# A change to a kernel

A Trainium2 kernel in raw Bass. Each change is traced through the code before it is run; then its result is given, and at the end why.

## The inputs

From the reference program:

~~~python
kernel_name = 'mk_seq_postln_d1_jaxref_r4_b56138'
_drawn_inputs = setup_inputs
def setup_inputs(seed: int=0):
    np.random.seed(seed)
    _w = jnp.asarray
    def _L0_attn_setup():
        import jax, jax.numpy as jnp
        import numpy as np
        import math
        D_MODEL = 512
        NUM_HEADS = 16
        HEAD_DIM = D_MODEL // NUM_HEADS
        key = jax.random.key(seed)
        k_x, k_wqkv, k_bqkv, k_wo, k_bo = jax.random.split(key, 5)
        B, S = (2, 512)
        scale = 1.0 / math.sqrt(D_MODEL)
        return {'x': jax.random.normal(k_x, (B, S, D_MODEL), dtype=jnp.float32), 'w_qkv': jax.random.normal(k_wqkv, (3 * D_MODEL, D_MODEL), dtype=jnp.float32) * scale, 'b_qkv': jax.random.normal(k_bqkv, (3 * D_MODEL,), dtype=jnp.float32) * 0.01, 'w_out': jax.random.normal(k_wo, (D_MODEL, D_MODEL), dtype=jnp.float32) * scale, 'b_out': jax.random.normal(k_bo, (D_MODEL,), dtype=jnp.float32) * 0.01}
    _L0_attn_in = _L0_attn_setup()
    def _L0_ffn_setup():
        import jax, jax.numpy as jnp
        import numpy as np
        ZERO_POINT = 128.0
        def _dequant(wq, scale):
            return (wq.astype(jnp.float32) - ZERO_POINT) * scale[:, None]
        key = jax.random.key(seed)
        ks = jax.random.split(key, 7)
        H, I = (512, 2048)
        B, S = (2, 512)
        hidden_state = jax.random.normal(ks[0], (B, S, H), dtype=jnp.float32)
        gate_w = jax.random.randint(ks[1], (I, H), 0, 64, dtype=jnp.int32)
        up_w = jax.random.randint(ks[2], (I, H), 0, 64, dtype=jnp.int32)
        down_w = jax.random.randint(ks[3], (H, I), 0, 64, dtype=jnp.int32)
        gate_scale = jax.random.uniform(ks[4], (I,), dtype=jnp.float32) * 0.02
        up_scale = jax.random.uniform(ks[5], (I,), dtype=jnp.float32) * 0.02
        down_scale = jax.random.uniform(ks[6], (H,), dtype=jnp.float32) * 0.02
        return {'hidden_state': hidden_state, 'gate_w': gate_w, 'gate_scale': gate_scale, 'up_w': up_w, 'up_scale': up_scale, 'down_w': down_w, 'down_scale': down_scale}
    _L0_ffn_in = _L0_ffn_setup()
    _d = {'L0_attn_x': _L0_attn_in['x'], 'L0_attn_w_qkv': _L0_attn_in['w_qkv'], 'L0_attn_b_qkv': _L0_attn_in['b_qkv'], 'L0_attn_w_out': _L0_attn_in['w_out'], 'L0_attn_b_out': _L0_attn_in['b_out'], 'L0_ffn_gate_w': _L0_ffn_in['gate_w'], 'L0_ffn_gate_scale': _L0_ffn_in['gate_scale'], 'L0_ffn_up_w': _L0_ffn_in['up_w'], 'L0_ffn_up_scale': _L0_ffn_in['up_scale'], 'L0_ffn_down_w': _L0_ffn_in['down_w'], 'L0_ffn_down_scale': _L0_ffn_in['down_scale']}
    _x0 = _d['L0_attn_x']
    _d['L0_attn_x'] = jax.random.normal(jax.random.fold_in(jax.random.key(seed), 1), (4, 512, 512), dtype=_x0.dtype)
    del _x0
    return _d
def setup_inputs(seed=0):
    import zlib
    import numpy as np
    out = dict(_drawn_inputs(seed))
    spreads = {}
    factors = {}
    for name, (base, spread) in spreads.items():
        noise = np.random.default_rng([zlib.crc32(name.encode()), seed]).standard_normal(out[name].shape)
        drawn = base * np.exp(spread * noise) if base else spread * noise
        out[name] = jnp.asarray(drawn.astype(out[name].dtype))
    for name, factor in factors.items():
        out[name] = (out[name] * factor).astype(out[name].dtype)
    return out
~~~

## The kernel

This version passes the check below. Parts that the changes do not touch are left out, as marked.

~~~python
import concourse.bass as bass
from concourse import mybir
from contextlib import ExitStack
from itertools import chain
def postln_block_kernel(nc: bass.Bass, x, w_qkv, b_qkv, w_out, b_out, gate_w, gate_scale, up_w, up_scale,
                        down_w, down_scale, out):
    F32, F32R, I32, U32 = mybir.dt.float32, mybir.dt.float32r, mybir.dt.int32, mybir.dt.uint32
    BF16 = mybir.dt.bfloat16
    ALU, ACT = mybir.AluOpType, mybir.ActivationFunctionType
    P = 128
    B, S, D = x.shape
    HD = 32
    H = D // HD
    I = gate_w.shape[0]
    ND = D // P
    NT = S // P
    NI = I // P
    HG = P // HD
    NG = H // HG
    NE = 3 * D
    QH = NT // 2
    GROUPS = B * NG
    SCALE = float(HD) ** -0.5
    EPS = 1e-5
    ZERO_POINT = 128.0
    EXACT = 257
    FLOOR = -3.0e38
    TPR = 4
    STEPS = 16
    SCORE_STEPS = {0: (0, (2,)), 3: (0, (3,)), 8: (1, (0, 1))}
    PER_GROUP = len(SCORE_STEPS)
    MAX_STEPS = {0: (0, 2, (0, 1, 2, 3)), 3: (0, 3, (0, 1)), 4: (0, 3, (2, 3)),
                 8: (1, 0, (0, 1, 2, 3)), 9: (1, 1, (0, 1)), 10: (1, 1, (2, 3))}
    EXP_STEPS = {1: (0, 2, (0, 1)), 2: (0, 2, (2, 3)), 4: (0, 3, (0, 1)), 5: (0, 3, (2, 3)),
                 9: (1, 0, (0, 1)), 10: (1, 0, (2, 3)), 11: (1, 1, (0, 1)), 13: (1, 1, (2, 3))}
    def tasks_of(hf):
        pairs = [(hf, kb, heads, (QH * hf, QH * hf + 1)) for kb in range(QH * hf + 1) for heads in ((0, 1), (2, 3))]
        return pairs + [(hf, QH * hf + 1, tuple(range(HG)), (QH * hf + 1,))]
    TASKS = tasks_of(0) + tasks_of(1)
    BLOCKS = len(TASKS)
    TASK_STEPS = [0, 0, 2, 8, 8, 10, 10, 12, 12, 15]
    PRODUCTS = [(0, 1), (2,), (3, 4), (5, 6), (7, 8), (9,)]
# ... lines 43 to 49 stand in the diff
    W_STEPS = {(0, 4): 8, (0, 7): 9, (1, 2): 12, (1, 4): 10, (1, 7): 11, (1, 9): 13, (1, 13): 14, (2, 2): 15}
    W_ORDER = list(range(8)) + [W_STEPS[at] for at in sorted(W_STEPS)]
    def w_tile(kind, n):
        return W_TILES.index((kind, n))
    def w_row(i):
        kind, n = W_TILES[i]
        return "qkvo".index(kind) * D + n * P
# ... lines 57 to 62 stand in the diff
        if G == 0:
            return [("v", 0, t) for t in range(NT)], EVEN
# ... lines 65 to 91 stand in the diff
        for n, job in enumerate(jobs):
            step = next(s for s in range(STEPS) if sum(counts[:s + 1]) >= MM * (n + 1))
# ... lines 94 to 105 stand in the diff
            self.busy[job] = i
        def end(self, job):
            self.now += 1
            self.ended[self.busy.pop(job)] = self.now
        def whole(self, *jobs):
            for job in jobs:
                self.start(job)
                self.end(job)
        def part(self, jobs, done, count):
            for n in range(done, done + count):
                if n % MM == 0:
                    self.start(jobs[n // MM])
                if n % MM == MM - 1:
                    self.end(jobs[n // MM])
    banks = Banks()
    banks.whole(("x", 0, 0), ("w", 0), ("x", 0, 1), ("x", 0, 2), ("x", 0, 3), ("w", 1), ("q", 0), ("k", 0), ("w", 2),
# ... lines 122 to 127 stand in the diff
                banks.whole(("x", G // NG + 1, t))
            if (G, s) in W_STEPS:
                banks.whole(("w", W_STEPS[G, s]))
# ... lines 131 to 141 stand in the diff
    up_short = nc.dram_tensor("up_short", (I, D), BF16, kind="Internal").ap()
    down_short = nc.dram_tensor("down_short", (D, I), BF16, kind="Internal").ap()
    x_v = x.rearrange("b (t p) d -> b p t d", p=P)
    y1_v = y1_dram.rearrange("(b t p) d -> b p t d", p=P, t=NT)
    out_v = out.rearrange("b (t p) d -> b p t d", p=P)
    assert NI // TPR == B
    scan_v = [w.rearrange("(r t p) c -> r p t c", p=P, t=TPR) for w in (gate_w, up_w)] + [
        down_w.rearrange("(t p) (r c) -> r p t c", p=P, c=TPR * P)]
    gate_v = gate_w.rearrange("(i p) d -> i p d", p=P)
    up_v = up_w.rearrange("(i p) d -> i p d", p=P)
    down_v = down_w.rearrange("(t p) (r c) -> r t p c", p=P, c=TPR * P)
    FIRST_PIECES = [("g", 0), ("u", 0), ("g", 1), ("u", 1), ("d", 0, 0), ("d", 0, 1)]
    def pieces_at(i, short=False):
        first = [("d", 0, 2), ("d", 0, 3)] if i == 0 else []
        ahead = [("g", i + 2), ("u", i + 2)] if i + 2 < NI else []
        r, t = i // TPR + 1, i % TPR
        if r == NI // TPR:
            return first + ahead + [("y", t)]
        if short:
            return first + ahead + ([("d", r, 2 * t - NT), ("d", r, 2 * t - NT + 1)] if t >= QH else [])
        return first + ahead + [("d", r, t)]
    PIECES = FIRST_PIECES + [p for i in range(NI) for p in pieces_at(i)]
    WEIGHTS = [p for p in PIECES if p[0] != "y"]
    SHORT_PIECES = FIRST_PIECES + [p for i in range(NI) for p in pieces_at(i, True)]
    SHORT_WEIGHTS = [p for p in SHORT_PIECES if p[0] != "y"]
    INTS = 2
# ... lines 168 to 173 left out
    TURNS = list(range(9)) + [("y", 0)] + list(range(9, 12)) + [("y", 2)] + list(range(12, NI))
    LOADS = len(scan_v) * B
# ... lines 176 to 181 left out
    with ctx:
        def sb(name, shape, dt=F32, where=ctx):
            return where.enter_context(nc.sbuf_tensor(name, shape, dt))
        def sem(name):
            return ctx.enter_context(nc.semaphore(name))
# ... lines 187 to 206 left out
        attT_hi[1] = sb("attT_hi1", [P, NG, S], F32R, att)
        attT_lo[1] = sb("attT_lo1", [P, NG, S], F32R, att)
        v_tok[1] = sb("v_tok1", [P, NT, D], F32, att)
        scan_buf = sb("scan_buf", [P, NT, D], F32, att)
        attT_hi[0] = sb("attT_hi0", [P, NG, S], F32R, att)
        attT_lo[0] = sb("attT_lo0", [P, NG, S], F32R, att)
# ... lines 213 to 218 left out
        neg_max = sb("neg_max", [P, NT, HG], F32, att)
        row_sum = sb("row_sum", [P, NT, HG], F32, att)
        inv_sum = sb("inv_sum", [P, NT, HG], F32, att)
        sb("level_inverse", [P, LEVEL_INVERSE], F32, att)
        inv_wide = sb("inv_wide", [P, NT, HG, HD], F32, att)
# ... lines 224 to 226 left out
        bias_qk = sb("bias_qk", [P, 2 * NG], F32, att)
# ... lines 228 to 231 left out
        probs = [sb(f"probs{qb}", [P, HG, P_WIDTH[qb]], F32, att) for qb in range(NT)]
        probsT = sb("probsT", [P, SLOTS, HG * P], F32, att)
        att.close()
        ffn = ExitStack()
        hid_hi = sb("hid_hi", [P, HIDS, S], F32R, ffn)
# ... lines 237 to 241 left out
        d_scaled = sb("d_scaled", [P, NT, D], F32, ffn)
        kept = ExitStack()
        hid_hi_more = sb("hid_hi_more", [P, KEPT_FIRST - MORE_FIRST, S], F32R, kept)
        hid_lo_more = sb("hid_lo_more", [P, KEPT_FIRST - MORE_FIRST, S], F32R, kept)
        kept.close()
        stage_0 = sb("stage_0", [P, 3, ND, TPR * P], BF16, ffn)
        stage_1 = sb("stage_1", [P, 3, ND, TPR * P], BF16, ffn)
        stage = [stage_0, stage_1, stage_2, stage_0]
        w_int = sb("w_int", [P, INTS, D], I32, ffn)
        d_scale = sb("d_scale", [P, D], F32, ffn)
        g_scale = sb("g_scale", [P, NI], F32, ffn)
        u_scale = sb("u_scale", [P, NI], F32, ffn)
        SPARE = D - 2 * NI
        sb("spare", [P, SPARE], F32, ffn)
        gateT = sb("gateT", [P, ND, I], F32R, ffn)
        upT = sb("upT", [P, ND, I], F32R, ffn)
        downT = sb("downT", [P, NI, D], F32R, ffn)
        silu = sb("silu", [P, 2, S], F32, ffn)
        hid = sb("hid", [P, 2, S], F32, ffn)
        w_shift = sb("w_shift", [P, SHIFTS, D], F32, ffn)
        ffn.close()
        raw = ExitStack()
        sb("ahead_of_weights", [P, 2 * HIDS * S + ND * S + (NT + INTS + 1) * D + 3 * ND * TPR * P + 2 * NI + SPARE], F32, raw)
        gateT_wide = sb("gateT_wide", [P, ND, I], F32, raw)
        upT_wide = sb("upT_wide", [P, ND, I], F32, raw)
        downT_wide = sb("downT_wide", [P, NI, D], F32, raw)
# ... lines 268 to 274 stand in the diff
        pool_step = sem("pool_step")
        act_warm = sem("act_warm")
        bias_qk_loaded = sem("bias_qk_loaded")
        bias_v_loaded = sem("bias_v_loaded")
        bias_o_loaded = sem("bias_o_loaded")
        x_first = [sem(f"x_first{t}") for t in range(NT)]
        w_loaded = [sem(f"w_loaded{i}") for i in range(NW)]
        w_hi_done = sem("w_hi_done")
# ... lines 283 to 290 stand in the diff
        exp_done = sem("exp_done")
        inv_done = sem("inv_done")
        inv_widened = sem("inv_widened")
        pv_full = sem("pv_full")
        normed = sem("normed")
        att_hi_done = sem("att_hi_done")
        att_ready = sem("att_ready")
        stat_done = sem("stat_done")
        mv_done = sem("mv_done")
        var_done = sem("var_done")
        rstd_done = sem("rstd_done")
        y1_done = sem("y1_done")
        y1_stored = sem("y1_stored")
        third_stored = sem("third_stored")
        scan_loaded = sem("scan_loaded")
        scanned = sem("scanned")
        scan_rows_done = sem("scan_rows_done")
        scan_top_done = sem("scan_top_done")
        scan_done = sem("scan_done")
        scales_loaded = sem("scales_loaded")
        fw_loaded = [sem(f"fw_loaded{i}") for i in range(INTS)]
        fw_shifted = sem("fw_shifted")
        short_ready = [sem(f"short_ready{r}") for r in range(CHUNKS)]
        staged = [[sem(f"staged_{kind}{r}") for r in range(CHUNKS)] for kind in "gud"]
        piece_full = sem("piece_full")
# ... lines 316 to 325 left out
        hid_done = sem("hid_done")
        hid_hi_done = sem("hid_hi_done")
        hid_ready = sem("hid_ready")
        down_full = sem("down_full")
        d_done = sem("d_done")
        z2_done = sem("z2_done")
        stat2_done = sem("stat2_done")
        mv2_done = sem("mv2_done")
        var2_done = sem("var2_done")
        rstd2_done = sem("rstd2_done")
        out_done = sem("out_done")
        out_stored = sem("out_stored")
        def wait_alone(eng, sem, value):
            value = eng.to_reg(value) if not isinstance(value, int) else value
            eng.wait_ge(consts_ready, 1)
            eng.wait_ge(sem, value)
        def turns_of(ahead):
            return TURNS if ahead else list(range(NI))
        def piece_place(piece, weights):
            gateT, upT, downT = weights
            kind, n = piece[:2]
            if kind == "g":
                return gateT[:, :, n * P:(n + 1) * P]
            if kind == "u":
                return upT[:, :, n * P:(n + 1) * P]
            if kind == "d":
# ... lines 352 to 358 stand in the diff
            return hid_hi[:, i % HIDS, :], hid_lo[:, i % HIDS, :]
        def full_by(n, weights):
            return n + 1 if weights is wide_weights else sum(piece[0] == "y" for piece in PIECES[:n + 1])
        def piece_evicted(piece, order=WEIGHTS):
            if piece[0] == "y":
                return yT_kept, piece[1] + 1
            return fw_placed, order.index(piece) + 1
        def wait_full(eng, *job):
            i, n = PLACE[job]
            eng.wait_ge(work_full[i], n + 1)
        def wait_drained(eng, *job):
            i, n = PLACE[job]
            eng.wait_ge(work_drained[i], n + 1)
        def bank_of(*job):
            return work[PLACE[job][0]]
        def drained_of(*job):
            return work_drained[PLACE[job][0]]
        def evict_task(eng, G, i, copy):
            wait_full(eng, "t", G, i)
            copy(probsT[:, (G * BLOCKS + i) % SLOTS, :], bank_of("t", G, i)[:, :]).then_inc(drained_of("t", G, i), 1)
        def residual(b):
            return scan_buf if b == LAST else z_tok
        block = ctx.enter_context(nc.Block())
        @block.sync
        def _(sp):
# ... lines 384 to 404 left out
            def load_x_ahead(b):
                for t in range(NT):
                    wait_full(sp, "x", b - 1, t)
                if b < B:
# ... lines 409 to 436 left out
            for G in range(GROUPS):
                b, g = divmod(G, NG)
                if SCAN_FIRST <= G < SCAN_FIRST + LOADS:
                    load_scan(G - SCAN_FIRST)
                if g == 2 and b == LAST:
                    sp.wait_ge(scanned, LOADS * PER_SCAN)
                    sp.dma_start(scan_buf[:, :, :], x_v[b]).then_inc(z_loaded, 16)
                if g == 2 and b + 2 <= B:
                    load_x_ahead(b + 2)
                if g == 3 and b > 0:
                    if b == LAST:
                        wait_full(sp, "o", LAST - 1, NT - 1)
# ... lines 449 to 453 left out
            for j in range(HG):
                sp.wait_ge(score_full[j], GROUPS * PER_GROUP)
# ... lines 456 to 459 left out
            for t in range(NT):
                wait_full(sp, "x", B, t)
            sp.dma_start(x_tok[:, :, :], y1_v[1]).then_inc(y_loaded, 16)
            load_short(1)
            for t in range(NT):
                wait_drained(sp, "o", B - 1, t)
# ... lines 466 to 471 left out
            store_y1(B - 1)
            sp.wait_ge(third_stored, 16 * NT)
            sp.wait_ge(y1_stored, 16 * (B - 1) * NT)
# ... lines 475 to 479 left out
            def ffn_batch(b, ahead):
                if ahead:
# ... lines 482 to 486 left out
            with sp.Fori(1, B - 1) as b:
                ffn_batch(b, True)
            ffn_batch(B - 1, False)
            store_out(B - 1)
            sp.wait_ge(out_stored, 16 * B * NT)
        @block.gpsimd
        def _(pool):
# ... lines 494 to 512 left out
            def att_lo(G):
                b, g = divmod(G, NG)
# ... lines 515 to 517 left out
            def widen_inverse(G):
                wait_alone(pool, inv_done, 2 * (G + 1))
                nc.gpsimd.tensor_copy(inv_wide[:, :, :, :], inv_sum[:, :, :].unsqueeze(3).broadcast_to(
                    (P, NT, HG, HD))).then_inc(inv_widened, 1)
# ... lines 522 to 536 left out
            def store_third():
                for t in range(NT):
                    pool.wait_ge(y1_done, (LAST - 1) * NT + t + 1)
                    nc.gpsimd.dma_start(y1_v[LAST - 1][:, t, :], z_tok[:, t, :]).then_inc(third_stored, 16)
# ... lines 541 to 545 left out
            for G in range(GROUPS):
                b, g = divmod(G, NG)
                if G > 0:
                    att_lo(G - 1)
                if g == 2 and b == LAST:
                    add_bias(LAST)
                if G == GROUPS - 1:
# ... lines 553 to 562 left out
            att_lo(GROUPS - 1)
            for t in range(NT):
                apply_norm(B - 1, t)
            for j in range(HG):
                pool.wait_ge(score_full[j], GROUPS * PER_GROUP)
# ... lines 568 to 574 left out
            with pool.Fori(0, B - 1) as b:
                root(b, var2_done, rstd2_done)
            for t in range(NT):
                pool.wait_ge(var2_done, B + t)
                nc.gpsimd.tensor_tensor(ln_rstd[:, t:t + 1], ln_var[:, t:t + 1], half_power[:, t:t + 1],
                                        ALU.pow).then_inc(rstd2_done, 1)
                if t < QH:
                    pool.wait_ge(rstd2_done, LAST + t + 1)
# ... lines 583 to 585 left out
        def _(act):
# ... lines 587 to 598 left out
            def exponential(G, qb, j):
                act.wait_ge(max_done, (G * NT + qb) * HG + j + 1)
# ... lines 601 to 607 left out
            def att_hi(G):
                b, g = divmod(G, NG)
# ... lines 610 to 625 left out
            for j in range(HG):
# ... lines 627 to 629 left out
            for j in range(HG):
# ... lines 631 to 633 left out
            for G in range(GROUPS):
                b, g = divmod(G, NG)
                for s in range(STEPS):
                    for t in x_at(G, s):
                        x_hi(b + 1, t)
                    if s in EXP_STEPS:
                        ahead, qb, heads = EXP_STEPS[s]
                        for j in heads if G + ahead < GROUPS else ():
                            exponential(G + ahead, qb, j)
# ... lines 643 to 654 left out
            att_hi(GROUPS - 1)
# ... lines 656 to 688 left out
            def gate_out(b, i, bank):
                act.wait_ge(gate_full, b * NI + i + 1)
                nc.scalar.activation(silu[:, i % 2, :], bank[:, :], ACT.Silu,
                                     scale=g_scale[:, i:i + 1]).then_inc(silu_done, 1)
            def hidden_hi(b, i):
                act.wait_ge(hid_done, b * NI + i + 1)
# ... lines 695 to 700 left out
            def first_batch(weights):
                for n in range(len(FIRST_PIECES)):
                    if n == 0:
                        wait_full(act, "k", GROUPS - 1)
                    if FIRST_PIECES[n] == ("d", 0, 0):
                        wait_full(act, "o", B - 1, NT - 1)
                        act.wait_ge(res_ready, B)
# ... lines 708 to 710 left out
                for i in range(NI):
# ... lines 712 to 719 left out
                    count = len(pieces_at(i, weights is exact_weights))
                    for m in range(early, count):
                        evict_piece(n + m, weights)
                    n += count
# ... lines 724 to 731 left out
            def ffn_batch(b, ahead):
                turns = turns_of(ahead)
# ... lines 734 to 742 left out
                if ahead:
                    for c in range(ND):
                        y_hi(b, c)
            with act.Fori(1, B - 1) as b:
                ffn_batch(b, True)
            ffn_batch(B - 1, False)
        @block.vector
        def _(dve):
# ... lines 751 to 763 left out
            def queries_or_keys(kind, G):
                wait_full(dve, kind, G)
                chunk = "qk".index(kind) * NG + G % NG
                nc.vector.tensor_scalar((q_sb, k_sb)["qk".index(kind)][G % 2][:, :], bank_of(kind, G)[:, :],
                                        bias_qk[:, chunk:chunk + 1], None, ALU.add).then_inc(drained_of(kind, G), 1)
            def values(b, t):
                wait_full(dve, "v", b, t)
                nc.vector.tensor_tensor(v_tok[b % 2][:, t, :], bank_of("v", b, t)[:, :], bias_v[:, :],
                                        ALU.add).then_inc(drained_of("v", b, t), 1)
            def tile_max(G, qb, j):
# ... lines 774 to 776 left out
                nc.vector.tensor_tensor_reduce(
                    out=probs[qb][:, j, :], in0=score[j][:, first:first + w], in1=causal[:, S - w:S], scale=-SCALE, scalar=-FLOOR,
                    op0=ALU.add, op1=ALU.min, accum_out=neg_max[:, qb, j:j + 1]).then_inc(max_done, 1)
            def inverse_sum(G, hf):
                qbs = slice(QH * hf, QH * (hf + 1))
                dve.wait_ge(exp_done, (G * NT + QH * (hf + 1)) * HG)
                nc.vector.reciprocal(inv_sum[:, qbs, :], row_sum[:, qbs, :]).then_inc(inv_done, 1)
            def normalise(G):
                wait_drained(dve, "r", G)
                dve.wait_ge(pv_full, G + 1)
                nc.vector.tensor_tensor(attT[:, :], pv_acc[:, :], attT[:, :], ALU.mult).then_inc(normed, 1)
# ... lines 788 to 798 left out
            def outputs(b, t):
                wait_full(dve, "o", b, t)
                if t == 0:
                    dve.wait_ge(res_ready, b + 1)
                    if b == LAST:
# ... lines 804 to 809 left out
            def take(job):
                if job[0] in "qk":
                    queries_or_keys(*job)
                if job[0] == "v":
                    values(*job[1:])
                if job[0] == "o":
                    outputs(*job[1:])
# ... lines 817 to 827 left out
            for qb in range(QH):
                for j in range(HG):
# ... lines 830 to 837 left out
            for G in range(GROUPS):
                b, g = divmod(G, NG)
                if G == GROUPS - 1:
                    dve.wait_ge(scanned, LOADS * PER_SCAN)
                    nc.vector.tensor_reduce(scan_rows[:, :], scan_sums[:, :], mybir.AxisListType.X, ALU.max).then_inc(scan_rows_done, 1)
                for s in range(STEPS):
                    for job in ENDED.get(G * STEPS + s, []):
                        take(job)
                    if s in MAX_STEPS:
                        ahead, qb, heads = MAX_STEPS[s]
                        for j in heads if G + ahead < GROUPS else ():
                            tile_max(G + ahead, qb, j)
# ... lines 850 to 862 left out
                    for job in ENDED.get(G * STEPS + s, []):
                        if job[0] == "o":
                            output_statistics(*job[1:])
                    if g == 2 and s == 9 and b > 0:
                        variance(b - 1, mv_done, var_done)
            normalise(GROUPS - 1)
            for t in range(NT):
                outputs(B - 1, t)
                output_statistics(B - 1, t)
            def hidden(b, i, bank):
                dve.wait_ge(up_full, b * NI + i + 1)
                dve.wait_ge(silu_done, b * NI + i + 1)
                nc.vector.scalar_tensor_tensor(out=hid[:, i % 2, :], in0=bank[:, :], scalar=u_scale[:, i:i + 1],
                                               in1=silu[:, i % 2, :], op0=ALU.mult, op1=ALU.mult).then_inc(hid_done, 1)
# ... lines 877 to 884 left out
            def drain_down(b, t):
                dve.wait_ge(down_full, LAST * NI + t + 1 if isinstance(b, int) and b == LAST else (b + 1) * NI)
# ... lines 887 to 902 left out
            variance(B - 1, mv_done, var_done)
# ... lines 904 to 909 left out
            def ffn_batch(b, ahead):
                steps = finish(b - 1)
                for n, i in enumerate(turns_of(ahead)):
                    if not isinstance(i, tuple):
                        hidden(b, i, up_acc[n % 2])
                        next(steps, None)
                if ahead:
                    y_lo(b)
                    for t in range(NT):
                        drain_down(b, t)
            with dve.Fori(1, B - 1) as b:
                ffn_batch(b, True)
            ffn_batch(B - 1, False)
            dve.wait_ge(r_loaded, LAST * 16 + 16)
            for t in range(NT):
                drain_down(LAST, t)
                add_residual(LAST, t)
                dve.wait_ge(mv2_done, LAST * NT + t + 1)
                nc.vector.tensor_scalar(ln_var[:, t:t + 1], ln_mv[:, t, 1:2], EPS, None, ALU.add).then_inc(var2_done, 1)
            dve.wait_ge(out_done, LAST * NT + QH)
            for t in range(QH, NT):
                apply_norm(LAST + t, t, rstd2_done, out_done)
        @block.tensor
        def _(pe):
            pe.wait_ge(consts_ready, 1)
            def bank_for(*job):
# ... lines 936 to 942 stand in the diff
                pe.wait_ge(w_loaded[i], 16)
                acc = bank_for("w", i)
                for c in range(ND):
                    last = nc.tensor.transpose(acc[:, c * P:(c + 1) * P], w_stage[:, i, c * P:(c + 1) * P], ident[:, :])
                last.then_inc(full_of("w", i), 1)
            def transpose_x(b, t):
                if b == 0:
                    pe.wait_ge(x_first[t], 16)
                elif t == 0:
                    pe.wait_ge(x_loaded, b * 16)
                acc = bank_for("x", b, t)
                for c in range(ND):
                    last = nc.tensor.transpose(acc[:, c * P:(c + 1) * P], x_tok[:, t, c * P:(c + 1) * P], ident[:, :])
                last.then_inc(full_of("x", b, t), 1)
            def project(kind, G):
                b, g = divmod(G, NG)
                if g == 0 and kind == "q" and b > 0:
                    for t in range(NT):
                        wait_drained(pe, "x", b, t)
                if b == 0 and G > 0:
                    wait_drained(pe, "w", w_tile(kind, g))
                acc = bank_for(kind, G)
                e = slice(w_row(w_tile(kind, g)), w_row(w_tile(kind, g)) + P)
                terms = [(wT_hi, xT_hi), (wT_lo, xT_hi), (wT_hi, xT_lo)]
                order = ([(c, n) for n in range(3) for c in range(ND)] if G == 0 else
                         [(c, n) for c in range(ND) for n in range(3)])
                for at, (c, n) in enumerate(order):
# ... lines 970 to 977 left out
                                wait_drained(pe, "x", 0, t)
                    w, xT = terms[n]
                    last = nc.tensor.matmul(acc[:, :], w[:, c, e], xT[:, c, :], start=at == 0, stop=at == MM - 1)
                    if at == MM - 1:
                        last.then_inc(full_of(kind, G), 1)
                    yield
            def project_values(b, t):
                wait_drained(pe, "x", b, t)
                if b == 0 and t == 0:
                    for n in range(NT):
                        wait_drained(pe, "w", w_tile("v", n))
                acc = bank_for("v", b, t)
                tok = slice(t * P, (t + 1) * P)
                for c in range(ND):
                    for n, (a, w) in enumerate(((xT_hi, wT_hi), (xT_hi, wT_lo), (xT_lo, wT_hi))):
                        last = nc.tensor.matmul(acc[:, :], a[:, c, tok], w[:, c, 2 * D:3 * D], start=c == 0 and n == 0,
                                                stop=c == ND - 1 and n == 2)
                        if c == ND - 1 and n == 2:
                            last.then_inc(full_of("v", b, t), 1)
                        yield
            def project_out(b, t):
                if b == 0 and t == 0:
                    for n in range(ND):
                        wait_drained(pe, "w", w_tile("o", n))
                acc = bank_for("o", b, t)
# ... lines 1003 to 1009 stand in the diff
                                                stop=c == NG - 1 and n == 2)
                        if c == NG - 1 and n == 2:
                            last.then_inc(full_of("o", b, t), 1)
                        yield
            def products(job):
                if job[0] in "qk":
                    return project(*job)
                return project_values(*job[1:]) if job[0] == "v" else project_out(*job[1:])
            def scores(G, qbs):
                if qbs[0] == 0:
                    wait_drained(pe, "q", G)
                    wait_drained(pe, "k", G)
                if G > 0 or qbs[0] > 0:
                    pe.wait_ge(max_done, (G * NT + qbs[0]) * HG)
                first = 0
                for qb in qbs:
                    w = P_WIDTH[qb]
                    for j in range(HG):
                        rows = slice(j * HD, (j + 1) * HD)
                        last = nc.tensor.matmul(score[j][:, first:first + w], q_sb[G % 2][rows, qb * P:(qb + 1) * P],
                                                k_sb[G % 2][rows, 0:w], start=True, stop=True)
                        if qb == qbs[-1]:
                            last.then_inc(score_full[j], 1)
                    first += w
            def transpose_task(G, i):
                hf, kb, heads, qbs = TASKS[i]
                if i == 0 or TASKS[i - 1][0] != hf:
                    pe.wait_ge(exp_done, (G * NT + QH * hf + 1) * HG + HG // 2)
                elif i == 1 or TASKS[i - 2][0] != hf:
                    pe.wait_ge(exp_done, (G * NT + QH * hf + 2) * HG)
                acc = bank_for("t", G, i)
                blocks = [(j, qb) for j in heads for qb in qbs]
# ... lines 1042 to 1045 left out
            def weighted_values(G, m):
                b, g = divmod(G, NG)
                if m == 0 and G > 0:
                    pe.wait_ge(normed, G)
                hf, kb, _, qbs = TASKS[PRODUCTS[m][0]]
# ... lines 1051 to 1056 left out
                for j in range(HG):
                    i = next(i for i in PRODUCTS[m] if j in TASKS[i][2])
                    first_col = TASKS[i][2].index(j) * w
                    h = g * HG + j
                    last = nc.tensor.matmul(pv_acc[j * HD:(j + 1) * HD, q], v_tok[b % 2][:, kb, h * HD:(h + 1) * HD],
# ... lines 1062 to 1076 left out
            transpose_x(0, 3)
            transpose_weights(1)
            for kind in "qk":
                for _ in project(kind, 0):
                    pass
            transpose_weights(2)
            transpose_weights(3)
            scores(0, (0, 1))
            for n, kind in enumerate("qk"):
                for _ in project(kind, 1):
                    pass
                transpose_weights(2 * n + 4)
                transpose_weights(2 * n + 5)
            outs = [project_out(B - 1, t) for t in range(NT)]
            for G in range(GROUPS):
                b, g = divmod(G, NG)
                jobs, counts = FILLING[G]
                between_tasks = chain(*(products(job) for job in jobs))
                for s in range(STEPS):
                    for m in products_at(STEPS) if s == 0 and G > 0 else ():
                        weighted_values(G - 1, m)
                    if s in SCORE_STEPS:
                        for m in products_at(s):
                            weighted_values(G, m)
                        ahead, qbs = SCORE_STEPS[s]
# ... lines 1102 to 1111 stand in the diff
                        transpose_x(b + 1, t)
                    if (G, s) in W_STEPS:
                        transpose_weights(W_STEPS[G, s])
                    if s == INVERSE_STEP:
                        transpose_inverse(G)
                    for m in products_at(s) if s not in SCORE_STEPS else ():
                        weighted_values(G, m)
                    for _ in range(counts[s]):
                        next(between_tasks)
                for _ in between_tasks:
# ... lines 1122 to 1128 stand in the diff
                for _ in out_t:
                    pass
            def ffn(weights, form):
                w_gate, w_up, w_down = weights
                short = weights is exact_weights
                order = SHORT_WEIGHTS if short else WEIGHTS
                def transpose_y(b, c, acc):
                    if c == 0:
                        pe.wait_ge(y_loaded, b * 16)
                    for t in range(NT):
                        last = nc.tensor.transpose(acc[:, t * P:(t + 1) * P], x_tok[:, t, c * P:(c + 1) * P], ident[:, :])
                    return last
                def transpose_piece(n):
# ... lines 1142 to 1147 stand in the diff
                    if piece[0] == "y":
                        transpose_y(1, piece[1], acc).then_inc(piece_full, 1)
                        return
                    m = WEIGHTS.index(piece)
                    pe.wait_ge(fw_shifted, m + 1)
                    for c in range(TPR):
                        last = nc.tensor.transpose(acc[:, c * P:(c + 1) * P], w_shift[:, m % SHIFTS, c * P:(c + 1) * P],
                                                   ident[:, :])
                    last.then_inc(piece_full, 1)
                def gate_up(b, i, n, arrived):
                    cols = slice(i * P, (i + 1) * P)
                    for kind, w, acc, full in (("g", w_gate, gate_acc, gate_full), ("u", w_up, up_acc, up_full)):
                        if isinstance(b, int) and b == 0:
                            pe.wait_ge(*piece_evicted((kind, i), order))
                        for c in range(ND):
                            if i == 0 and kind == "g":
                                arrived(c)
                            nc.tensor.matmul(acc[n][:, :], w[:, c, cols], form(xT_hi[:, c, :]), start=c == 0, stop=False)
                            last = nc.tensor.matmul(acc[n][:, :], w[:, c, cols], form(xT_lo[:, c, :]), start=False, stop=c == ND - 1)
                        last.then_inc(full, 1)
                def down_block(b, i, t):
                    tok = slice(t * P, (t + 1) * P)
                    hi, lo = hid_place(b, i)
                    nc.tensor.matmul(down_acc[t][:, :], form(hi[:, tok]), w_down[:, i, :], start=i == 0, stop=False)
                    return nc.tensor.matmul(down_acc[t][:, :], form(lo[:, tok]), w_down[:, i, :], start=False,
                                            stop=i == NI - 1)
                def down(b, i):
                    pe.wait_ge(hid_ready, b * NI + i + 1)
                    if i == 0:
                        pe.wait_ge(d_done, b * NT + 1)
# ... lines 1178 to 1183 stand in the diff
                            if i < HELD[t]:
                                down_block(b, i, t)
                        return
                    down_tiles(b, i, range(NT))
                def down_tiles(b, i, tiles):
                    for t in tiles:
                        last = down_block(b, i, t)
                        if t == NT - 1:
                            last.then_inc(down_full, 1)
                pe.wait_ge(max_done, GROUPS * NT * HG)
                n = 0
                for piece in FIRST_PIECES:
# ... lines 1196 to 1212 stand in the diff
                    if i >= 1:
                        r, t = divmod(i - 1, TPR)
                        pe.wait_ge(*piece_evicted(("d", r, t if short else ND - 1), order))
                        down(0, i - 1)
                    transpose_piece(n)
                    n += 1
                pe.wait_ge(*piece_evicted(("d", CHUNKS - 1, ND - 1), order))
                down(0, NI - 1)
                pe.wait_ge(yT_kept, ND)
                def ffn_batch(b, ahead):
                    turns = turns_of(ahead)
                    for n, i in enumerate(turns):
                        if n >= 2:
                            before = turns[n - 2]
                            if isinstance(before, tuple):
                                pe.wait_ge(yT_kept, b * ND + before[1] + 2)
                            else:
                                pe.wait_ge(hid_done, b * NI + before + 1)
                        if isinstance(i, tuple):
                            for c in (i[1], i[1] + 1):
                                transpose_y(b + 1, c, (gate_acc, up_acc)[c % 2][n % 2]).then_inc(yT_full, 1)
                            continue
                        gate_up(b, i, n % 2, lambda c: pe.wait_ge(yT_done, (b - 1) * ND + c + 1))
                        if ahead and i == NI - 2:
                            pe.wait_ge(hid_ready, b * NI + i)
                            down_tiles(b, i - 1, range(QH))
                            continue
                        if ahead and i == NI - 1:
                            down_tiles(b, i - 2, range(QH, NT))
                        if i >= 1:
                            down(b, i - 1)
                    if ahead:
                        down(b, NI - 1)
                with pe.Fori(1, B - 1) as b:
                    ffn_batch(b, True)
                ffn_batch(B - 1, False)
                pe.wait_ge(hid_ready, LAST * NI + NI - 1)
                for i in range(HELD[-1], HELD[1]):
                    down_block(LAST, i, NT - 1)
                pe.wait_ge(hid_ready, LAST * NI + NI)
                for t in range(NT):
                    for i in range(HELD[t] if t < NT - 1 else HELD[1], NI):
                        last = down_block(LAST, i, t)
# ... lines 1256 to 1280 left out
~~~

## The check

Each version is built for the chip and then run in the instruction-level simulator with its race detector on. The run must end, and the outputs must be finite and agree with the reference within bounds. A version can fail by a data race, a semaphore race, a deadlock, NaN or inf, wrong values, a read of memory that it has not written, or a refusal by the build. The simulator fills memory that was never written with NaN and refuses most reads of bytes that still belong to an earlier tile. The race detector takes semaphore waits and drains, with what follows from them, as order. Queue order serves between TensorE's matmuls and transposes, except in the row-tile case below; on another engine it does not order a compute instruction's write after an earlier compute instruction's read, whatever the distance. It also counts as data races, when nothing orders them, two engines on one PSUM bank and 32-partition quadrant, reads included; two matmuls from different row tiles of one tiling mode into one bank and quadrant; and two Pool instructions in which different Q7 cores both read or both write the same 16 partitions, the cores being counted from each operand's start partition. A wait on an engine's compute instruction covers its earlier compute instructions. Most reads of SBUF or PSUM bytes last written under another tensor's name are refused, padding included.

## Change 1, to the kernel above

~~~diff
--- before.py
+++ after.py
@@ -43,7 +43,8 @@
     PRODUCT_STEPS = [8, 8, 12, 12, STEPS, STEPS]
     INVERSE_STEP = 15
     SLOTS = 6
-    X_STEPS = [4, 4, 6, 6]
+    X_STEPS = [1, 2, 5, 6]
+    X_FIRST = [2, 4, 5, 6]
     W_TILES = [(kind, n) for n in range(2) for kind in "qk"] + [("v", t) for t in range(NT)] + [
         (kind, n) for n in range(2, NG) for kind in "qk"] + [("o", n) for n in range(ND)]
     NW = len(W_TILES)
@@ -57,6 +58,7 @@
     MM = 3 * ND
     LAST = B - 1
     EVEN = [8, 0, 0, 4, 0, 4, 8, 0, 6, 0, 6, 0, 6, 0, 0, 6]
+    AMONG_X = [4, 4, 0, 4, 0, 4, 8, 0, 6, 0, 6, 0, 6, 0, 0, 6]
     def filling(G):
         b, g = divmod(G, NG)
         ahead = [("q", G + 2), ("k", G + 2)] if G + 2 < GROUPS else []
@@ -65,27 +67,21 @@
         if G == 1:
             return [("q", 2), ("k", 2), ("q", 3)], [8, 0, 0, 4, 0, 4, 8, 3, 0, 3, 2, 0, 0, 4, 0, 0]
         if G == 2:
-            return [("k", 3)] + ahead, [8, 0, 0, 4, 0, 0, 0, 0, 6, 0, 6, 0, 6, 0, 0, 6]
+            return [("k", 3)] + ahead, [8, 4, 0, 0, 0, 0, 0, 0, 6, 0, 6, 0, 6, 0, 0, 6]
         if g == 0:
             return [("v", b, QH), ("v", b, QH + 1)] + ahead, EVEN
         if g == 1:
             return [("o", b - 1, 0), ("o", b - 1, 1)] + ahead, EVEN
         if g == 3:
             return ([("v", b + 1, 0), ("v", b + 1, 1)] + ahead, EVEN) if b < LAST else ([], [0] * STEPS)
-        before = [("o", b - 1, t) for t in range(QH, NT)] if b > 0 else []
-        jobs = before + ahead
-        counts, skip = list(EVEN), 2 * MM - len(before) * MM
-        for s in range(STEPS):
-            taken = min(skip, counts[s])
-            counts[s], skip = counts[s] - taken, skip - taken
-            counts[s] = max(0, min(counts[s], MM * len(jobs) - sum(counts[:s])))
-        return jobs, counts
+        before = [("o", b - 1, t) for t in range(QH, NT)]
+        return (before + ahead, AMONG_X) if b < LAST else (before, AMONG_X[:8] + [0] * (STEPS - 8))
     def tasks_at(s):
         return [i for i in range(BLOCKS) if TASK_STEPS[i] == s]
     def products_at(s):
         return [m for m in range(len(PRODUCTS)) if PRODUCT_STEPS[m] == s]
     def x_at(G, s):
-        return [t for t in range(NT) if X_STEPS[t] == s] if G % NG == 2 else []
+        return [t for t in range(NT) if (X_STEPS if G > NG else X_FIRST)[t] == s] if G % NG == 2 else []
     FILLING = [filling(G) for G in range(GROUPS)]
     ENDED = {}
     for G, (jobs, counts) in enumerate(FILLING):
@@ -94,12 +90,13 @@
             ENDED.setdefault(G * STEPS + step + 1, []).append(job)
     WORK = 3
     PLACE = {}
-    OUT_STEP = 5
+    OUT_STEP, EARLY, LATE = 5, (QH, QH + 1), (0, 1)
     class Banks:
         def __init__(self):
-            self.uses, self.ended, self.busy, self.now = [0] * WORK, list(range(-WORK, 0)), {}, 0
-        def start(self, job):
-            free = [i for i in range(WORK) if i not in self.busy.values()]
+            self.uses, self.ended, self.busy, self.now = [0] * (WORK + HG), list(range(-WORK - HG, 0)), {}, 0
+            self.count = WORK
+        def start(self, job, among=None):
+            free = [i for i in among or range(self.count) if i not in self.busy.values()]
             i = min(free, key=lambda n: self.ended[n])
             PLACE[job] = (i, self.uses[i])
             self.uses[i] += 1
@@ -122,6 +119,10 @@
                 ("w", 3), ("q", 1), ("w", 4), ("w", 5), ("k", 1), ("w", 6), ("w", 7))
     for G, (jobs, counts) in enumerate(FILLING):
         for s in range(STEPS):
+            if G == GROUPS - 1 and s == OUT_STEP:
+                for t in EARLY:
+                    banks.start(("o", B - 1, t))
+                banks.count = WORK + HG
             for i in tasks_at(s):
                 banks.whole(("t", G, i))
             for t in x_at(G, s):
@@ -131,11 +132,9 @@
             if s == INVERSE_STEP:
                 banks.whole(("r", G))
             banks.part(jobs, sum(counts[:s]), counts[s])
-    for t in range(QH):
-        PLACE["o", B - 1, t] = (WORK + t, 0)
-    for t in range(QH, NT):
-        banks.start(("o", B - 1, t))
-    for t in range(QH, NT):
+    for t in LATE:
+        banks.start(("o", B - 1, t), [i for i in range(WORK + HG) if i not in (WORK, WORK + 1)])
+    for t in range(NT):
         banks.end(("o", B - 1, t))
     y1_dram = nc.dram_tensor("y1_scratch", (B * S, D), F32, kind="Internal").ap()
     gate_short = nc.dram_tensor("gate_short", (I, D), BF16, kind="Internal").ap()
@@ -268,7 +267,7 @@
         raw.close()
         exact_weights, wide_weights = (gateT, upT, downT), (gateT_wide, upT_wide, downT_wide)
         bank = [ctx.enter_context(nc.psum_tensor(f"bank{i}", [P, 512], F32)) for i in range(8)]
-        score, work, pv_acc = bank[0:HG], bank[HG:HG + WORK] + bank[0:QH], bank[HG + WORK]
+        score, work, pv_acc = bank[0:HG], bank[HG:HG + WORK] + bank[0:HG], bank[HG + WORK]
         gate_acc, up_acc, down_acc = bank[0:4:2], bank[1:4:2], bank[4:8]
         piece_bank = [gate_acc[1], up_acc[1]]
         consts_ready = sem("consts_ready")
@@ -283,8 +282,8 @@
         x_loaded = sem("x_loaded")
         z_loaded = sem("z_loaded")
         res_ready = sem("res_ready")
-        work_full = [sem(f"work_full{i}") for i in range(WORK + QH)]
-        work_drained = [sem(f"work_drained{i}") for i in range(WORK + QH)]
+        work_full = [sem(f"work_full{i}") for i in range(WORK + HG)]
+        work_drained = [sem(f"work_drained{i}") for i in range(WORK + HG)]
         x_hi_done = sem("x_hi_done")
         score_full = [sem(f"score_full{j}") for j in range(HG)]
         max_done = sem("max_done")
@@ -352,7 +351,7 @@
                 return downT[:, TPR * n:TPR * (n + 1), piece[2] * P:(piece[2] + 1) * P]
             return yT_next[:, n, :].rearrange("p (t q) -> p t q", t=NT)
         def first_bank(i):
-            return 1 if i == 0 else 0
+            return 1 if i == 1 else 0
         def hid_place(b, i):
             if isinstance(b, int) and b == LAST and MORE_FIRST <= i < KEPT_FIRST:
                 return hid_hi_more[:, i - MORE_FIRST, :], hid_lo_more[:, i - MORE_FIRST, :]
@@ -936,7 +935,11 @@
                 i, n = PLACE[job]
                 if n > 0:
                     pe.wait_ge(work_drained[i], n)
+                elif i >= WORK:
+                    pe.wait_ge(max_done, (GROUPS * NT - 1) * HG + i - WORK + 1)
                 return work[i]
+            def wait_at_rest(i):
+                pe.wait_ge(work_drained[i], banks.uses[i])
             def full_of(*job):
                 return work_full[PLACE[job][0]]
             def transpose_weights(i):
@@ -1003,7 +1006,7 @@
                 tok = slice(t * P, (t + 1) * P)
                 att_hi, att_lo = attT_hi[b % 2], attT_lo[b % 2]
                 for c in range(NG):
-                    if t == 0:
+                    if t == 0 or b == LAST:
                         pe.wait_ge(att_ready, b * NG + c + 1)
                     for n, (a, w) in enumerate(((att_hi, wT_hi), (att_hi, wT_lo), (att_lo, wT_hi))):
                         last = nc.tensor.matmul(acc[:, :], a[:, c, tok], w[:, c, NE:NE + D], start=c == 0 and n == 0,
@@ -1102,10 +1105,10 @@
                         if G + ahead < GROUPS:
                             scores(G + ahead, qbs)
                     if G == GROUPS - 1 and s == OUT_STEP:
-                        for t in range(QH):
-                            pe.wait_ge(max_done, (G * NT + NT - 1) * HG + t + 1)
-                            for _ in range(MM - 3):
-                                next(outs[t])
+                        for heads in (2, 1):
+                            for t in EARLY:
+                                for _ in range(3 * heads):
+                                    next(outs[t])
                     for i in tasks_at(s):
                         transpose_task(G, i)
                     for t in x_at(G, s):
@@ -1122,7 +1125,7 @@
                     pass
             for m in products_at(STEPS):
                 weighted_values(GROUPS - 1, m)
-            for t in range(QH, NT):
+            for t in LATE:
                 for _ in range(MM - 3):
                     next(outs[t])
             for out_t in outs:
@@ -1142,6 +1145,8 @@
                     piece = PIECES[n]
                     if short and piece[0] != "y":
                         return
+                    if n < 2:
+                        wait_at_rest(WORK + 2 + n)
                     if n >= 2 and (not short or PIECES[n - 2][0] == "y"):
                         pe.wait_ge(*piece_evicted(PIECES[n - 2], order))
                     acc = piece_bank[n % 2]
@@ -1178,6 +1183,8 @@
                         if isinstance(b, int) and b == 0:
                             for t in range(NT):
                                 wait_drained(pe, "o", B - 1, t)
+                            for i in range(WORK):
+                                wait_at_rest(i)
                             pe.wait_ge(normed, GROUPS)
                     if isinstance(b, int) and b == LAST:
                         for t in range(NT):
@@ -1196,17 +1203,19 @@
                     transpose_piece(n)
                     n += 1
                 for i in range(NI):
-                    if i == 1:
-                        for t in range(QH):
-                            wait_drained(pe, "o", B - 1, t)
-                    if i >= 2:
+                    if i < 2:
+                        wait_at_rest(WORK + 2 * i)
+                        wait_at_rest(WORK + 2 * i + 1)
+                    if i == 2:
+                        pe.wait_ge(hid_done, 1)
+                    if i > 2:
                         pe.wait_ge(hid_done, i)
-                    if i == 0 and not short:
+                    if i == 1 and not short:
                         pe.wait_ge(*piece_evicted(PIECES[n - 1]))
                         pe.wait_ge(*piece_evicted(PIECES[n - 2]))
                     gate_up(0, i, first_bank(i), lambda c: [wait_drained(pe, "x", B, t) for t in range(NT)] if c == 0 else None)
-                    if i == 0 and not short:
-                        pe.wait_ge(hid_done, 1)
+                    if i == 1 and not short:
+                        pe.wait_ge(hid_done, 2)
                     for piece in pieces_at(i)[:-1]:
                         transpose_piece(n)
                         n += 1
~~~

### Trace

1. Hunks in order.
- `X_STEPS` becomes [1,2,5,6]; `X_FIRST` [2,4,5,6] serves G=2. Moves the "x" jobs (xT_hi, xT_lo, work banks).
- `AMONG_X` added; G=2 counts shift 4 from step 3 to step 1; g=2 groups use `AMONG_X`.
- `OUT_STEP, EARLY, LATE`; `Banks` grows to 7 slots, `count` 3 until G=15 step 5.
- EARLY "o" jobs start at G=15 s=5; LATE jobs placed after the loop, not on 3 or 4.
- `work` = bank4,5,6,0,1,2,3; `work_full`/`work_drained` 7 each.
- `first_bank` is 1 for i=1, formerly for i=0.
- `bank_for` waits `max_done` on first use of slots 3..6; `wait_at_rest` added.
- `project_out` waits `att_ready` for every t at b=LAST.
- PE: EARLY tiles run 9 matmuls at step 5, LATE 9 after the group.
- FFN: `wait_at_rest` before pieces 0,1, in `down`, and at i<2; `hid_done` waits move.

2. Counts. MM=12. `AMONG_X` sums 4+4+4+4+8+6+6+6+6=48, four jobs. G=14: `AMONG_X[:8]` sums 24, two jobs. G=2: 8+4+24=36, three jobs. All match; `next(between_tasks)` never runs dry.

3. Do the moved x transposes overwrite xT while a projection still reads it? At G=6 jobs are o(0,2), o(0,3), q8, k8. Cumulative counts: 4,8,8,12,12,16,24,24,30 (s8). q8 starts at s8, after x t=3 at s6, and waits `wait_drained(pe, "x", b, t)`. Last readers of batch 1's xT are q7, k7 in G=5, earlier on PE; the x drain follows `wait_full` on a later PE instruction, which covers them. At G=2, ("k",3) reads batch 0's xT: 8+4 matmuls finish at s1; the first x job is at s2 (`X_FIRST`). q4 starts at s8. Ordered. At G=14, `x_at` gives ("x",4,t) at steps 1,2; PE waits `x_loaded` 64, sent by `load_x_ahead(4)` at G=10; its body for b=B is left out.

4. Does a drain order deadlock? G=2: k3 ends at s1, `ENDED` step 34; DVE takes it at s2 instead of s4. scores(3,(0,1)) at s8 needs it. At G=6, o(0,2) holds one bank s0..s3, x0 (s1), x1 (s2), t2 (s2) rotate on two. ACT does `x_hi(b+1,t)` at the same step via `x_at`, before the exponentials. x0 reuses the bank of t0 (s0), evicted at its step. x1 takes t1's bank, t2 takes x0's. Each drain belongs to an earlier or equal step of its engine; who finishes the x drain (lo part) and evicts tasks is left out. No cycle shows.

5. Placement at G=15 (no jobs). Tasks: t0,t1 at s0, t2 at s2. With three slots rotating, call the slot of t0 A, t1 B, t2 C; ended order A<B<C. At s5 o(3,2)→A, o(3,3)→B, both busy. count=7; initial `ended` is -7..-1, so slots 3,4,5,6 are oldest. s8: t3→3, t4→4. s10: t5→5, t6→6. s12: t7→C, t8→3. s15: t9→4, r→5. LATE excludes 3,4 and busy A,B: free are C (ended at t7), 5 (r), 6 (t6). o(3,0)→6, o(3,1)→C. uses: slot3 2, slot4 2, slot5 2, slot6 2. No `min` of an empty list.

6. Do the transposes into score banks meet DVE's reads? Slot 3+j is bank j = `score[j]`. First use waits `max_done >= 63*4 + j+1` = 253..256. The last `tile_max(15,3,j)` increments to (15*4+3)*4+j+1 = 253+j. Match; it covers the last read of bank j. The score matmuls into bank j by row tile j are complete since DVE waited on them. `tile_max(15,3,(2,3))` sits at DVE step 4, needing PE step 3 only. Closed by that wait.

7. EARLY accumulation. o(3,2) first `next` calls `bank_for`, waits A drained from t0. heads=2: c=0,1 for t=2, then t=3; heads=1: c=2 each. 6+3=9=MM-3. Waits `att_ready` 13,14,15; 15 is att of G=14, made by Pool `att_lo(14)` at the start of its G=15. The former code needed 15 at the same step for t=0. c=3 needs 16, waited in the closing loop. `b == LAST` closes the gap that t=0 no longer runs first. A and B stay out of rotation while open, so no foreign `start=True` clears their bits; the Trainium skill, "PSUM — Partial Sum Buffer", states that such clearing is per bank and 32-partition quadrant written.

8. LATE. o(3,0) on slot 6, n=1, waits work_drained[6]≥1 (t6 evicted). o(3,1) on C waits t7's drain. `weighted_values` waits on tasks by `PLACE`. `full_of` increments: slot 6 gets t6 then o(3,0); DVE `outputs(3,t)` waits n+1. Closing order t=0..3 matches DVE's order.

9. Semaphore values on `work_drained`: each use waits for the earlier drain before the write, so increments on one slot are chained; `wait_at_rest` waits the final count. If an x or w job increments once per use, as `wait_drained` n+1 implies, the totals are reached.

10. FFN entry, wide path. piece 0 into bank2 waits slot 5 at rest (t5, r drained); piece 1 into bank3 waits slot 6 (o(3,0) drained by DVE `outputs`). Does "r" drained cover every read of bank2? `normalise` reads `attT`, in SBUF, after `wait_drained("r")`, so yes. DVE `outputs(3,0)` needs `res_ready`, independent of FFN pieces. No cycle.

11. First batch banks. `gate_acc` = bank0, bank2; `up_acc` = bank1, bank3. i=0 now uses index 0: bank0, bank1, after `wait_at_rest(3)`, `(4)`: t8, t9 evicted. i=1 uses bank2, bank3 after `wait_at_rest(5)`, `(6)`. i=2 uses bank0/1 and waits `hid_done` 1, hidden(0) done, which waited `silu_done`. i=3 waits `hid_done` 3, hidden(2). Correct.

12. Pieces against i=1 on the piece banks. Wide path: before gate_up(1) the last two pieces are evicted; after it `hid_done` 2 precedes the next `transpose_piece`. Do evictions on ACT deadlock? ACT's loop with `early` (lines 712 to 719) is left out; printed: for each i, `evict_piece` follows. Pieces of i=0 are transposed during PE's i=0 with no need of gate 1, and ACT evicts them in its i=0 turn. At i=1 ACT must run `gate_out(0,1)` before evicting pieces of i=1, since PE now holds those behind `hid_done` 2. If `early` evicts some first, the wide path hangs; that line is unprinted. The scan picks the path; weights in 0..63 are small integers, pointing to the exact, short path.

13. Short path. Only "y" pieces transpose, at i=12..15 (r=4), into bank2/3. Before the "y" pieces, bank2/3's last readers are gate_out(1) and hidden(1); PE waited `hid_done` ≥3 at i=3 onward. At n<2 the short path returns before `wait_at_rest`, covered at i=1. Does `silu[:, i%2]` or `hid` lose order from the weaker i=2 wait? Before: gate 2 after hidden(1). Now after hidden(0). `gate_out(2)` writes silu[0], last read by hidden(0): covered through `gate_full` 3. hidden(2) writes hid[0], read by hi/lo of i=0: PE did `down(0,0)` at i=1 with `hid_ready` 1 before gate_up(2), and hidden(2) waits `up_full` 3. Covered. hid_hi slot reuse: `HIDS` is left out.

14. `down_acc` banks 4..7: `down` at i=0 waits all four "o" drains, slots 0..2 at rest, and `normed` 16 for bank7. Ordered. SBUF aliasing of FFN tiles over attention tiles: ACT's `wait_full("o",3,3)` still marks PE's last attention matmul; silu and hid first writes follow gate 0, later on PE. Earlier, gate 1 waited o(3,0), o(3,1) drains; now only o(3,0) at i=1, and these drains read banks and the residual, whose aliasing lines are left out.

15. Weighing: no printed line yields a certain fault. The riskiest new access is the transposes t3..t6 into the score banks, closed by `pe.wait_ge(max_done, (GROUPS * NT - 1) * HG + i - WORK + 1)`, and gate_up(1) into bank3, closed by `wait_at_rest(WORK + 2 * i + 1)`. Remaining doubt lies in unprinted drain and aliasing code. The forecast is a pass.

Verdict before the run: it passes the check (chance of passing: 66 in 100).

### Result

The version read memory that it had not written, or went out of bounds.

~~~text
RuntimeError: Attempt to read data for sbuf tensor hid_hi (id: 53) accessed memory that's potentially conflicting with
  - attT_hi1 (line 183, 
~~~

## Trying a fix

The message says that a read under the name `hid_hi` touched bytes that still belong to `attT_hi1`; it is cut after that name. The change adds `for i in range(WORK): wait_at_rest(i)` inside `down(b, i)`, and so rebinds the parameter `i`. In `down(0, 0)` the wait `hid_ready >= 1` is made with `i` = 0. The loop then leaves `i` = WORK - 1 = 2, so `down_tiles(b, i, range(NT))` runs block 2: it reads `hid_hi[:, 2 % HIDS, :]`, which likely no hidden tile has filled yet, with `w_down[:, 2, :]` and `start` false. A repair has to leave `i` alone; this one also keeps the three waits. Another loop name does that at the source. The other added loops overwrite no parameter or loop name that is used afterwards.

~~~diff
--- before.py
+++ after.py
@@ -1184,6 +1184,6 @@
                             for t in range(NT):
                                 wait_drained(pe, "o", B - 1, t)
-                            for i in range(WORK):
-                                wait_at_rest(i)
+                            for slot in range(WORK):
+                                wait_at_rest(slot)
                             pe.wait_ge(normed, GROUPS)
                     if isinstance(b, int) and b == LAST:
~~~

With `slot` as the loop name, `down(0, 0)` reads block 0, for which `hid_ready >= 1` stands, and opens each `down_acc` bank with `start` true. The waits stay the same, so the patch adds no order and no space. The remaining risk is a second fault that the first one hid: the reuse of banks 0 to 3 in the first batch, or aliasing in left-out lines. The printed waits cover those banks, so a pass is likely. Chance of passing: 86 in 100.

The patched version passed the check.

The pass confirms the cause: only the loop name differs from the failing version, so the three waits stay and nothing is given up. The patch cures the fault, and no other place needs it. The pass covers the new bank placement and the moved waits only together, since no run tested a hunk alone; the wide path is likely not taken with these weights. The patched version was not run on a chip.

## Why change 1 failed

Python decides the case: a loop variable belongs to the whole function and keeps its last value. Before the change, only tile loops over `t` stood in the `b` = 0 branch, so the parameter reached `down_tiles` intact.

A chip would be harmed (not run): block 0 is never added, stale bytes are multiplied, and without `start` the sums land on old data wherever the written-bit is set, as the Trainium skill, "PSUM — Partial Sum Buffer", states.

The trace in hindsight. The forecast of the trace was wrong. Step 14 reached the hunk and read it only as synchronisation: "`down` at i=0 waits all four "o" drains, slots 0..2 at rest, and `normed` 16 for bank7. Ordered." Running `down(0, 0)` by hand to its last line would have shown the changed index. Step 1 listed the hunk without its loop variable. Step 13's "PE did `down(0,0)` at i=1 with `hid_ready` 1" is true of the wait only. Step 15's "no printed line yields a certain fault" is false.

Step 4's "x1 takes t1's bank, t2 takes x0's" is also false: within a step `for i in tasks_at(s)` comes before `for t in x_at(G, s)`, so at s2 t2 takes t1's bank and x1 takes x0's. The patched version has this same placement, so the slip did not hide the fault. The counts and placements of steps 2, 3, 5 and 6 hold on recount, but step 3 is incomplete on G=14: with `X_STEPS`, the x jobs there come at steps 1, 2, 5 and 6. The hang suspected in step 12 and the aliasing doubt in step 14 concern lines that the patched version keeps unchanged.

To carry over. When a change inserts a loop into an existing function of the kernel builder, compare the loop variable with the function's parameters and the other names that it has bound, and follow the value of that name into the indices and `start` flags used after the loop.
